# A change to a kernel

A Trainium2 kernel in raw Bass. Each change is traced through the code before it is run; then its result is given, and at the end why.

## The inputs

From the reference program:

~~~python
kernel_name = 'mk_flamingo_gated_d4_seqx_r8_309f21'
~~~

The reference program's inputs, by name, type and shape:

~~~text
x: float32 [2, 512, 128]
ctx_1024: float32 [2, 77, 128]
mask_Bx1xSxS2_if1: int32 [2, 1, 512, 77]
g_xattn: float32 [4]
g_ffn: float32 [4]
L0_xattn_w_sim: float32 [384]
L0_xattn_b_sim: float32 [1]
L0_xattn_W_qv: float32 [512, 128]
L0_xattn_b_qv: float32 [128]
L0_ffn_w1_shared: float32 [128, 512]
L0_ffn_w2_shared: float32 [512, 128]
L0_ffn_w1_routed: float32 [8, 128, 512]
L0_ffn_w2_routed: float32 [8, 512, 128]
L0_ffn_w_router: float32 [128, 8]
L1_xattn_Wq: float32 [128, 1024]
L1_xattn_Wk: float32 [128, 1024]
L1_xattn_Wv: float32 [128, 1024]
L1_xattn_Wo: float32 [1024, 128]
L1_ffn_w1: float32 [512, 128]
L1_ffn_b1: float32 [512]
L1_ffn_w2: float32 [128, 512]
L1_ffn_b2: float32 [128]
L2_xattn_Wq: float32 [128, 128]
L2_xattn_Wk: float32 [128, 128]
L2_xattn_Wv: float32 [128, 128]
L2_xattn_Wo: float32 [128, 128]
L2_xattn_bo: float32 [128]
L2_ffn_w_gate: float32 [512, 128]
L2_ffn_w_up: float32 [512, 128]
L2_ffn_w_down: float32 [128, 512]
L3_xattn_Wq: float32 [128, 128]
L3_xattn_bq: float32 [128]
L3_xattn_Wk: float32 [128, 128]
L3_xattn_bk: float32 [128]
L3_xattn_Wv: float32 [128, 128]
L3_xattn_bv: float32 [128]
L3_ffn_Wr: float32 [128, 8]
L3_ffn_br: float32 [8]
L3_ffn_W1: float32 [8, 128, 512]
L3_ffn_b1: float32 [8, 512]
L3_ffn_W2: float32 [8, 512, 128]
L3_ffn_b2: float32 [8, 128]
~~~

## The kernel

This version passes the check below. Parts that the changes do not touch are left out, as marked.

~~~python
from contextlib import ExitStack
import numpy as np
import concourse.bass as bass
from concourse import mybir
ALU = mybir.AluOpType
ACT = mybir.ActivationFunctionType
F32 = mybir.dt.float32
BF16 = mybir.dt.bfloat16
F32R = mybir.dt.float32r
I32 = mybir.dt.int32
U32 = mybir.dt.uint32
AX = mybir.AxisListType.X
RMAX = bass.bass_isa.ReduceOp.max
RADD = bass.bass_isa.ReduceOp.add
P = 128
B, SEQ, D = 2, 512, 128
TB = SEQ // P
T = B * TB
R = 77
E = 8
FF = 512
C = FF // P
H = 16
HR = H * R
CH = -(-HR // P)
HB = 512 // R
HEADS = [(h, min(h + HB, H)) for h in range(0, H, HB)]
DH1, DH2 = 64, D // H
# ... lines 29 to 34 left out
HALVES = [(h, min(h + 3, half + H // 2)) for half in (0, H // 2) for h in range(half, half + H // 2, 3)]
TCH = [(c, min(c + 4, CH)) for c in range(0, CH, 4)]
EPS = 1e-5
# ... lines 38 to 44 stand in the diff
        self.use = {k: (i % len(banks), i // len(banks)) for i, k in enumerate(keys)}
        assert len(self.use) == len(keys)
    def bank(self, key):
        return self.banks[self.use[key][0]]
    def full(self, key):
        return self.full_sems[self.use[key][0]]
    def free(self, key):
        return self.free_sems[self.use[key][0]]
# ... lines 53 to 56 left out
    def filled(self, key):
        return self.full(key), self.use[key][1] + 1
    def freed(self, key):
        return self.free(key), self.use[key][1] + 1
def bank_keys():
# ... lines 62 to 91 left out
    for layer in ("L1x", "L2x"):
        t += [("lnT", layer, b) for b in range(B)]
        for n in range(T):
            if layer == "L2x" and n < B:
# ... lines 96 to 122 stand in the diff
    with ctx:
        def sb(name, shape, dt=F32):
# ... lines 125 to 141 left out
        wo1 = sb("wo1", [P, H * DH1 // P, D])
# ... lines 143 to 146 left out
        w2x = sb("w2x", [P, 4, D])
# ... lines 148 to 151 left out
        wr3 = sb("wr3", [P, E])
        br3 = sb("br3", [1, E])
        b1_3 = sb("b1_3", [P, E, C])
        ident = sb("ident", [P, P])
        identb = sb("identb", [P, P], BF16)
        ones = sb("ones", [P, P])
        iota8 = sb("iota8", [P, E])
        iotaj = sb("iotaj", [P, NB])
        before = sb("before", [P, P], BF16)
        onesb = sb("onesb", [P, P], BF16)
        headmask = sb("headmask", [P, H])
        magic = sb("magic", [P, 1])
        G = sb("G", [P, 8])
# ... lines 165 to 167 left out
        m1 = sb("m1", [P, B, HR])
        n1 = sb("n1", [P, B, CH, D])
# ... lines 170 to 173 left out
        m3 = sb("m3", [P, B * R])
        cb3 = sb("cb3_row", [1, B * R])
        v3 = sb("v3", [R, B, D])
# ... lines 177 to 179 left out
        guq = sb("guq", [P, 2, FF], BF16)
        dq = sb("dq", [P, C, D], BF16)
        wstat = sb("wstat", [P, 8])
        wall = sb("wall", [P, 8])
        wsc = sb("wsc", [P, 20])
# ... lines 185 to 189 left out
        lnT = sb("lnT", [P, T, P])
        lnTf = lnT[:, :, :].rearrange("p t n -> p (t n)")
        att_all = sb("att_all", [P, B * TB * (R + P)])
        att = att_all[:, 0:B * TB * R].rearrange("p (b t r) -> p b t r", b=B, t=TB)
        attT = att_all[0:R, B * TB * R:].rearrange("r (b n) -> r b n", b=B)
# ... lines 195 to 215 left out
        hT = sb("hT", [P, 2, C, TB * P])
        acc = sb("acc", [P, B, TB, D])
        pmax = sb("pmax", [P, 4, H])
        psums = sb("psums", [P, 4, 2, H])
        xqb = sb("xqb", [P, T, D], BF16)
        xqT = sb("xqT", [P, T * P], BF16)
        hmax = sb("hmax", [P, B * C + 2])
        hall = sb("hall", [P, 2])
        tsc = sb("tsc", [P, 8, T])
        gub = sb("gub", [P, 2, FF], BF16)
        sum3 = sb("sum3", [P, B])
# ... lines 227 to 229 left out
        b1s = sb("b1s", [P, B, C])
        pr = sb("pr", [P, 3, HR])
# ... lines 232 to 239 stand in the diff
        b2s = wb0[0:1, :, :]
        mask = att_all[:, 0:B * TB * R].rearrange("p (n r) -> p n r", r=R).bitcast(I32)
        cw1 = hqT[0:R, 0, 0:B * D].rearrange("r (b d) -> r b d", b=B)
        q2T = hqT
        o2T = hqT
        w1s = prodT
        w2s = acc[:, :, :, :].rearrange("p b t d -> p b (t d)")
# ... lines 247 to 260 left out
        pr4 = [pr[:, 0, :], pr[:, 1, :], pr[:, 2, :], att_all[:, 0:HR]]
# ... lines 262 to 266 left out
        banks = [ctx.enter_context(nc.psum_tensor(f"bank{i}", [P, 512], F32)) for i in range(8)]
# ... lines 268 to 271 left out
        S = ring("S", banks[0:4], s_keys)
        TR = ring("T", banks[4:6], t_keys)
        O = ring("O", banks[6:8], o_keys)
# ... lines 275 to 279 left out
        def loaded(name):
            return ld_sem[name], 16 * DMAS[name]
# ... lines 282 to 302 left out
        ln_ready = sem("ln_ready")
        var_ready = sem("var_ready")
        rstd_ready = sem("rstd_ready")
        xq_ready = sem("xq_ready")
        att_exp = sem("att_exp")
        att_ready = sem("att_ready")
# ... lines 309 to 315 left out
        p_exp = sem("p_exp")
        p_recip = sem("p_recip")
# ... lines 318 to 323 left out
        tscale_ready = sem("tscale_ready")
        gscale_ready = sem("gscale_ready")
        gq_ready = sem("gq_ready")
        gub_ready = sem("gub_ready")
        pick_ready = sem("pick_ready")
        biased = sem("biased")
# ... lines 330 to 338 stand in the diff
            if n % TB == TB - 1:
                return O.filled((layer, n // TB))
            g = T * (layer == "L2x") + n
            return pT_used, g + 1 - g // TB
# ... lines 343 to 412 left out
        def _(pool):
# ... lines 414 to 426 left out
            pool.affine_select(out=ident[:, :], in_=ident[:, :], compare_op=ALU.not_equal, fill=1.0,
                               base=0, pattern=[[-1, P]], channel_multiplier=1).then_inc(const_ready, 1)
            pool.affine_select(out=headmask[:, :], in_=headmask[:, :], compare_op=ALU.is_ge, fill=0.0,
                               base=0, pattern=[[-DH2, H]], channel_multiplier=1).then_inc(pool_step, 1)
            pool.wait_ge(pool_step, 4)
            pool.affine_select(out=headmask[:, :], in_=headmask[:, :], compare_op=ALU.is_ge, fill=0.0,
                               base=DH2 - 1, pattern=[[DH2, H]], channel_multiplier=-1).then_inc(const_ready, 1)
            pool.wait_ge(const_ready, 2)
            pool.tensor_copy(identb[:, :], ident[:, :]).then_inc(const_ready, 1)
            pool.iota(iotaj[:, :], pattern=[[1, NB]], base=0, channel_multiplier=0,
                      allow_small_or_imprecise_dtypes=True).then_inc(const_ready, 1)
            pool.memset(onesb[:, :], 1.0).then_inc(pool_step, 1)
# ... lines 439 to 446 stand in the diff
            inverse_root("L0x")
            pool.memset(xs[:, :, :], 0.0).then_inc(pool_step, 1)
            pool.wait_ge(pool_step, 6)
            pool.iota(xs[:, :, D:W].bitcast(I32), pattern=[[P, NB], [0, W - D]], base=K2 * T * P,
# ... lines 451 to 454 left out
            def add_bias(layer, bias, gate):
# ... lines 456 to 460 left out
                for b in range(B):
                    rows = x[:, b * TB:b * TB + TB, :]
                    pool.wait_ge(*ln_done(layer, b))
                    pool.tensor_tensor(rows, rows, bias[:, :].unsqueeze(1).to_broadcast([P, TB, D]),
                                       ALU.add).then_inc(biased, 1)
            def weight_totals():
                pool.wait_ge(wstat_ready, 1)
                pool.partition_all_reduce(wall[:, 0:2], wstat[:, 0:2], P, RMAX)
# ... lines 469 to 474 stand in the diff
                                       ALU.mult).then_inc(p_ready, 1)
            pool.wait_ge(*loaded("l0x"))
            add_bias("L0x", bqv0, 0)
# ... lines 478 to 500 left out
            pool.wait_ge(*loaded("l2x"))
# ... lines 502 to 509 stand in the diff
                act.wait_ge(*ring_.filled(key))
                act.activation(dst, src, ACT.Copy).then_inc(ring_.free(key), 1)
            def copy_chunks(key, dst, c0, c1):
                bank = TR.bank(key)
                act.wait_ge(*TR.filled(key))
                full = min(c1, HR // P)
                ins = act.activation(dst[:, c0:full, :],
                                     bank[:, 0:(full - c0) * P].rearrange("p (c k) -> p c k", k=P), ACT.Copy)
                if full < c1:
                    ins = act.activation(dst[0:HR - full * P, full, :],
                                         bank[0:HR - full * P, (full - c0) * P:(full - c0 + 1) * P], ACT.Copy)
                ins.then_inc(TR.free(key), 1)
            def transposed(layer, b):
                copy_out(TR, ("lnT", layer, b), lnTf[:, b * SEQ:b * SEQ + SEQ], TR.bank(("lnT", layer, b))[:, :])
            def quantised(layer, b):
                copy_out(TR, ("xqT", layer, b), xqT[:, b * SEQ:b * SEQ + SEQ],
                         TR.bank(("xqT", layer, b))[:, :].bitcast(BF16)[:, 0:SEQ])
# ... lines 527 to 594 left out
            for j in range(NB):
# ... lines 596 to 598 left out
                act.wait_ge(*S.filled(key))
                if j >= 3:
                    act.wait_ge(*O.filled(("dn", j - 3)))
                act.activation(hb[:, j % 3, :, :], S.bank(key)[:, :].rearrange("p (c k) -> p c k", c=C),
# ... lines 603 to 633 stand in the diff
            for b in range(B):
                for c in range(C):
                    key = ("h1", b, c)
# ... lines 637 to 682 stand in the diff
                if ring_.reused(key):
                    pe.wait_ge(*ring_.freed_before(key))
                return ring_.bank(key)
            def transpose_rows(layer, b, rows=ln):
                key = ("lnT", layer, b)
                bank = acquire(TR, key)
                pe.wait_ge(*ln_done(layer, b))
                for t in range(TB):
                    ins = pe.transpose(bank[:, t * P:t * P + P], rows[:, b * TB + t, 0:D], ident[:, :])
                ins.then_inc(TR.full(key), 1)
            def transpose_quantised(layer, b):
                key = ("xqT", layer, b)
                bank = acquire(TR, key)[:, :].bitcast(BF16)
                pe.wait_ge(xq_ready, B * (layer == "L2f") + b + 1)
                for t in range(TB):
                    ins = pe.transpose(bank[:, t * P:t * P + P], xqb[:, b * TB + t, :], identb[:, :])
                ins.then_inc(TR.full(key), 1)
# ... lines 700 to 879 left out
            def attention(layer):
# ... lines 881 to 894 left out
                def weighted(n):
# ... lines 896 to 898 left out
                    pe.wait_ge(*TR.freed(("pT", layer, n, len(TCH) - 1)))
                    for c in range(CH):
                        k = min(P, HR - c * P)
                        w, v = prT[0:k, n % 2, c, :], (n1 if layer == "L1x" else v2)[0:k, n // TB, c, :]
# ... lines 903 to 915 stand in the diff
                    pe.matmul(bank[:, :], w2x[:, 0, :], lnTf[:, b * SEQ:b * SEQ + SEQ],
                              start=True, stop=True).then_inc(S.full(("q2", b)), 1)
                if layer == "L2x":
# ... lines 919 to 921 left out
                    pe.wait_ge(*S.freed(("q2", 0)))
# ... lines 923 to 929 left out
                else:
                    pe.wait_ge(*lnT_done("L1x", 1))
                scores(1)
                scores(2)
                for n in range(T):
                    pe.wait_ge(p_ready, T * (layer == "L2x") + n + 1)
                    for i, (c0, c1) in enumerate(TCH):
                        if i == len(TCH) - 1:
# ... lines 938 to 952 stand in the diff
            pe.wait_ge(wq_ready, 1)
            for b in range(B):
                pe.wait_ge(*TR.freed(("xqT", "L1f", b)))
                for c in range(C):
                    bank = acquire(S, ("h1", b, c))
                    pe.matmul(bank[:, :], fw1q[:, c * P:c * P + P], xqT[:, b * SEQ:b * SEQ + SEQ],
                              start=True, stop=True).then_inc(S.full(("h1", b, c)), 1)
            for b in range(B):
                bank = acquire(O, ("L1f", b))
                pe.wait_ge(hq_ready, b + 1)
                for t in range(TB):
                    n = b * TB + t
                    for c in range(C):
                        ins = pe.matmul(bank[:, t * D:t * D + D], hqb[:, c, n * P:n * P + P], fw2q[:, c, :],
# ... lines 967 to 1048 stand in the diff
            def step(ins):
                steps[0] += 1
                ins.then_inc(dve_step, 1)
                dve.wait_ge(dve_step, steps[0])
# ... lines 1053 to 1071 left out
            def bc(v, n):
                return v.unsqueeze(2).to_broadcast([P, v.shape[1], n])
# ... lines 1074 to 1084 left out
            def head_blocks():
                dve.wait_ge(*S.freed("kv2"))
                dve.wait_ge(const_ready, 6)
                for b in range(B):
                    m = headmask[:, :].unsqueeze(2).to_broadcast([P, H, R])
                    def blocks(w):
                        return kv2T[:, w, b * R:b * R + R].unsqueeze(1).to_broadcast([P, H, R])
# ... lines 1092 to 1103 stand in the diff
                dve.tensor_tensor(att[:, b, :, :], att[:, b, :, :], bc(asum[:, b, :], R), ALU.mult).then_inc(att_ready, 1)
            for b in range(B):
                softmax_in(("sim", b), b)
                dve.tensor_reduce(bat[:, b, 0:1], amax[:, b, :], AX, ALU.max).then_inc(bmax_ready, 1)
# ... lines 1108 to 1217 left out
            for j in range(NB):
# ... lines 1219 to 1221 left out
                dve.wait_ge(*O.filled(key))
                dve.tensor_copy(ysb[:, j % 4, :], O.bank(key)[:, 0:D]).then_inc(O.free(key), 1)
                if j == 2:
                    weight_stats()
                if j == 8:
                    weight_quantise()
# ... lines 1228 to 1264 stand in the diff
            step(dve.reciprocal(wsc[:, 8:9], wsc[:, 3:4]))
            for b in range(B):
# ... lines 1267 to 1269 left out
                dve.tensor_scalar(xqb[:, b * TB:b * TB + TB, :], q, MAGIC, None, ALU.subtract).then_inc(xq_ready, 1)
# ... lines 1271 to 1296 left out
            def finish_l2x(b):
                ts = slice(b * TB, b * TB + TB)
                dve.wait_ge(biased, B + 1 + b + 2)
                update(("o2", b), b, 2)
                normalise("L2f", b)
                dve.wait_ge(*ln_done("L2f", b))
                step(dve.tensor_reduce(tsc[:, 0, ts], ln[:, ts, :], AX, ALU.max, apply_absolute_value=True))
                step(dve.tensor_scalar(tsc[:, 0, ts], tsc[:, 0, ts], 1e-5, 1.0 / QP, ALU.max, ALU.mult))
                step(dve.reciprocal(tsc[:, 1, ts], tsc[:, 0, ts]))
                for t in range(TB):
                    n = b * TB + t
                    ins = dve.tensor_scalar(qtmp[:, b, t, :], ln[:, n, :], tsc[:, 1, n:n + 1], MAGIC, ALU.mult, ALU.add)
                step(ins)
# ... lines 1310 to 1359 stand in the diff
                                         ALU.add).then_inc(S.free(key), 1)
                dve.wait_ge(*S.freed(key))
                step(dve.max(top3[:, b, :], sc3[:, b, :]))
                step(dve.max_index(top3i[:, b, :], top3[:, b, :], sc3[:, b, :]))
                e = dve.value_load(top3i[0:1, b, 0:1], min_val=0, max_val=E - 1)
                dve.tensor_copy(w1s[:, b, :], ex_flat[:, bass.ds(e * (2 * FF), FF)])
# ... lines 1366 to 1376 stand in the diff
    f = {k: np.asarray(v) for k, v in i.items()}
# ... lines 1378 to 1414 left out
~~~

## The check

Each version is built for the chip and then run in the instruction-level simulator with its race detector on. The run must end, and the outputs must be finite and agree with the reference within bounds. A version can fail by a data race, a semaphore race, a deadlock, NaN or inf, wrong values, a read of memory that it has not written, or a refusal by the build. The simulator fills memory that was never written with NaN and refuses most reads of bytes that still belong to an earlier tile.

## Change 1, to the kernel above

~~~diff
--- before.py
+++ after.py
@@ -38,7 +38,8 @@
 MAGIC = 1.5 * 2.0 ** 23
 MASKED = -(2.0 ** 100)
 QP = 127.0
-LAYERS = ["L0x", "L0f", "L1x", "L1f", "L2x", "L2f", "L3x", "L3f"]
+LAYERS = ["L0x", "L0f", "L1x", "L1f", "L2x", "L2f"]
+LN = [(layer, b) for layer in LAYERS for b in range(B)] + [("L3x", 0), ("L3f", 0), ("L3x", 1), ("L3f", 1)]
 class Ring:
     def __init__(self, banks, full, free, keys):
         self.banks, self.full_sems, self.free_sems = banks, full, free
@@ -96,27 +97,27 @@
                 s.append(("q2", n))
             s += [(layer, n, i) for i in range(len(HEADS))]
         for n in range(T):
+            if layer == "L2x" and n == T - 1:
+                t.append(("xqT", "L2f", 0))
             t += [("pT", layer, n, i) for i in range(len(TCH))]
             if n % TB == 0:
                 o.append((layer, n // TB))
-            if n % TB == TB - 1 and layer == "L2x":
-                o.append(("o2", n // TB))
+            if n == TB - 1 and layer == "L2x":
+                o.append(("o2", 0))
         if layer == "L1x":
             t += [("xqT", "L1f", b) for b in range(B)]
             s += [("h1", b, c) for b in range(B) for c in range(C)]
             o += [("L1f", b) for b in range(B)]
-    t += [("xqT", "L2f", b) for b in range(B)]
-    s += [(w, n) for n in range(T) for w in ("gate", "up")]
-    t += [("guT", n) for n in range(T)]
-    o += [("L2f", b) for b in range(B)]
-    t += [("lnT", "L3x", b) for b in range(B)]
-    s += [("s3", b) for b in range(B)]
-    t += [("aT3", b) for b in range(B)]
-    o += [("L3x", b) for b in range(B)]
-    t += [("lnT", "L3f", b) for b in range(B)]
-    s += [("pick", b) for b in range(B)]
-    s += [("h3", b, c) for b in range(B) for c in range(C)]
-    o += [("L3f", b) for b in range(B)]
+    o += [("L2f", 0), ("o2", 1), ("L3x", 0), ("L2f", 1), ("L3x", 1), ("L3f", 0), ("L3f", 1)]
+    s += [(w, n) for n in range(TB + 2) for w in ("gate", "up")]
+    s += [("s3", 0)]
+    s += [(w, n) for n in range(TB + 2, T) for w in ("gate", "up")]
+    s += [("pick", 0), ("s3", 1)] + [("h3", 0, c) for c in range(C)]
+    s += [("pick", 1)] + [("h3", 1, c) for c in range(C)]
+    t += [("guT", n) for n in range(TB)]
+    t += [("xqT", "L2f", 1), ("lnT", "L3x", 0), ("guT", TB), ("guT", TB + 1), ("aT3", 0)]
+    t += [("guT", n) for n in range(TB + 2, T)]
+    t += [("lnT", "L3f", 0), ("lnT", "L3x", 1), ("aT3", 1), ("lnT", "L3f", 1)]
     return s, t, o
 def program(nc, a, out):
     ctx = ExitStack()
@@ -232,8 +233,12 @@
         prT = sb("prT", [P, 2, CH, P])
         kv1T = hT[:, :, :, :].rearrange("p n c k -> p (n c k)")[:, 0:2 * NK1 * B * R].rearrange(
             "p (w c r) -> p w c r", w=2, c=NK1)
-        silu = pr[:, :, 0:FF]
-        guf = prT[:, :, 0:C, :].rearrange("p n c k -> p n (c k)")
+        n1f = n1[:, :, :, :].rearrange("p b c d -> p (b c d)")
+        silu = n1f[:, 0:2 * FF].rearrange("p (n k) -> p n k", n=2)
+        guf = n1f[:, 2 * FF:4 * FF].rearrange("p (n k) -> p n k", n=2)
+        att3 = m1[:, :, :].rearrange("p b n -> p (b n)")[:, E * D:E * D + B * TB * R].rearrange(
+            "p (b t r) -> p b t r", b=B, t=TB)
+        attT3 = wo1[0:R, :, :].rearrange("r c d -> r (c d)").rearrange("r (b n) -> r b n", b=B)
         hqb = wkv1[:, :, :].rearrange("p w n -> p (w n)").bitcast(BF16).rearrange("p (c n) -> p c n", c=C)
         guT = hqb[:, :, :].rearrange("p c n -> p (c n)").rearrange("p (t c k) -> p t c k", t=T, c=C)
         qtmp = wqT1[:, :, :].rearrange("p (b t) d -> p b t d", b=B)
@@ -330,9 +335,9 @@
         x_final = sem("x_final")
         stored = sem("stored")
         def ln_done(layer, b):
-            return ln_ready, 2 * LAYERS.index(layer) + b + 1
+            return ln_ready, LN.index((layer, b)) + 1
         def var_done(layer, b):
-            return var_ready, 2 * LAYERS.index(layer) + b + 1
+            return var_ready, LN.index((layer, b)) + 1
         def lnT_done(layer, b):
             return TR.freed(("lnT", layer, b))
         def pT_read(layer, n):
@@ -439,8 +444,8 @@
             pool.wait_ge(pool_step, 5)
             pool.affine_select(out=before[:, :], in_=onesb[:, :], compare_op=ALU.is_ge, fill=0.0,
                                base=-1, pattern=[[1, P]], channel_multiplier=-1).then_inc(const_ready, 1)
-            def inverse_root(layer):
-                for b in range(B):
+            def inverse_root(layer, bs=range(B)):
+                for b in bs:
                     pool.wait_ge(*var_done(layer, b))
                     pool.tensor_tensor(rstd[:, b * TB:b * TB + TB], var[:, b, :], minus_half[:, :],
                                        ALU.pow).then_inc(rstd_ready, 1)
@@ -469,6 +474,8 @@
                 pool.partition_all_reduce(wall[:, 2:5], wstat[:, 2:5], P, RADD).then_inc(wall_ready, 1)
             def normalise(layer):
                 for n in range(T):
+                    if layer == "L2x" and n == T - 1:
+                        inverse_root("L2f", [0])
                     pool.wait_ge(p_recip, T * (layer == "L2x") + n + 1)
                     v = pr4[n % 4].rearrange("p (h r) -> p h r", h=H)
                     pool.tensor_tensor(v, v, psums[:, n % 4, 1, :].unsqueeze(2).to_broadcast([P, H, R]),
@@ -502,8 +509,10 @@
             inverse_root("L2x")
             add_bias("L2x", bo2, 2)
             normalise("L2x")
-            for layer in ("L2f", "L3x", "L3f"):
-                inverse_root(layer)
+            inverse_root("L2f", [1])
+            for b in range(B):
+                inverse_root("L3x", [b])
+                inverse_root("L3f", [b])
         @block.scalar
         def _(act):
             def copy_out(ring_, key, dst, src):
@@ -603,31 +612,26 @@
                                ACT.Silu).then_inc(S.free(key), 1)
             shared(1)
             transposed("L1x", 0)
-            def attention(layer, scale):
-                base = T * (layer == "L2x")
-                def exps(n):
-                    act.wait_ge(*S.freed((layer, n, len(HEADS) - 1)))
-                    act.activation(pr4[n % 4], pr4[n % 4], ACT.Exp, scale=scale).then_inc(p_exp, 1)
-                if layer == "L2x":
-                    for b in range(B):
-                        transposed("L2x", b)
-                        copy_out(S, ("q2", b), q2T[:, b, :], S.bank(("q2", b))[:, :])
-                exps(0)
-                for n in range(T):
-                    if n >= 2:
-                        act.wait_ge(*pT_read(layer, n - 2))
-                    for i, (c0, c1) in enumerate(TCH):
-                        if i == len(TCH) - 1 and n == 0:
-                            exps(1)
-                        if i == len(TCH) - 1 and n + 2 < T:
-                            exps(n + 2)
-                        copy_chunks(("pT", layer, n, i), prT[:, n % 2, :, :], c0, c1)
-                    if layer == "L2x" and n == TB:
-                        copy_out(O, ("L2x", 0), o2T[:, 0, :], O.bank(("L2x", 0))[:, :])
-                if layer == "L2x":
-                    copy_out(O, ("L2x", 1), o2T[:, 1, :], O.bank(("L2x", 1))[:, :])
+            def exps(layer, n):
+                act.wait_ge(*S.freed((layer, n, len(HEADS) - 1)))
+                act.activation(pr4[n % 4], pr4[n % 4], ACT.Exp,
+                               scale=(DH1 if layer == "L1x" else DH2) ** -0.5).then_inc(p_exp, 1)
+            def p_copy(layer, n, i):
+                if i == 0 and n >= 2:
+                    act.wait_ge(*pT_read(layer, n - 2))
+                copy_chunks(("pT", layer, n, i), prT[:, n % 2, :, :], *TCH[i])
+            def attention_tile(layer, n):
+                p_copy(layer, n, 0)
+                p_copy(layer, n, 1)
+                if n == 0:
+                    exps(layer, 1)
+                if n + 2 < T:
+                    exps(layer, n + 2)
+                p_copy(layer, n, 2)
             transposed("L1x", 1)
-            attention("L1x", DH1 ** -0.5)
+            exps("L1x", 0)
+            for n in range(T):
+                attention_tile("L1x", n)
             for b in range(B):
                 quantised("L1f", b)
             act.wait_ge(s1_ready, 1)
@@ -637,46 +641,89 @@
                     act.wait_ge(*S.filled(key))
                     act.activation(hT[:, b, c, :], S.bank(key)[:, :], ACT.Gelu, bias=wsc[:, 4 + c:5 + c],
                                    scale=wsc[:, 2:3]).then_inc(S.free(key), 1)
-            attention("L2x", DH2 ** -0.5)
-            quantised("L2f", 0)
-            for n in range(T + 2):
-                if n < T:
-                    act.wait_ge(tscale_ready, n // TB + 1)
-                    if n >= 2:
-                        act.wait_ge(*S.freed(("up", n - 2)))
-                    act.wait_ge(*S.filled(("gate", n)))
-                    act.activation(silu[:, n % 2, :], S.bank(("gate", n))[:, :], ACT.Silu,
-                                   scale=tsc[:, 2, n:n + 1]).then_inc(S.free(("gate", n)), 1)
-                if n == 1:
-                    quantised("L2f", 1)
-                if 1 <= n <= T:
-                    m = n - 1
-                    act.wait_ge(gscale_ready, m + 1)
-                    act.activation(guf[:, m % 2, :], guf[:, m % 2, :], ACT.Identity, bias=magic[:, :],
-                                   scale=tsc[:, 5, m:m + 1]).then_inc(gq_ready, 1)
+            def weighted_copy(b):
+                copy_out(O, ("L2x", b), o2T[:, b, :], O.bank(("L2x", b))[:, :])
+            def gate_silu(n):
+                act.wait_ge(tscale_ready, n // TB + 1)
                 if n >= 2:
-                    m = n - 2
-                    copy_out(TR, ("guT", m), guT[:, m, :, :],
-                             TR.bank(("guT", m))[:, :].bitcast(BF16)[:, 0:FF].rearrange("p (c k) -> p c k", c=C))
-            for b in range(B):
-                transposed("L3x", b)
-            for b in range(B):
+                    act.wait_ge(*S.freed(("up", n - 2)))
+                act.wait_ge(*S.filled(("gate", n)))
+                act.activation(silu[:, n % 2, :], S.bank(("gate", n))[:, :], ACT.Silu,
+                               scale=tsc[:, 2, n:n + 1]).then_inc(S.free(("gate", n)), 1)
+            def gu_scale(m):
+                act.wait_ge(gscale_ready, m + 1)
+                act.activation(guf[:, m % 2, :], guf[:, m % 2, :], ACT.Identity, bias=magic[:, :],
+                               scale=tsc[:, 5, m:m + 1]).then_inc(gq_ready, 1)
+            def gu_copy(m):
+                copy_out(TR, ("guT", m), guT[:, m, :, :],
+                         TR.bank(("guT", m))[:, :].bitcast(BF16)[:, 0:FF].rearrange("p (c k) -> p c k", c=C))
+            def exp3(b):
                 act.wait_ge(*S.freed(("s3", b)))
-                act.activation(att[:, b, :, :], att[:, b, :, :], ACT.Exp, scale=D ** -0.5).then_inc(att_exp, 1)
-            for b in range(B):
-                copy_out(TR, ("aT3", b), attT[:, b, :], TR.bank(("aT3", b))[0:R, :])
-            for b in range(B):
+                act.activation(att3[:, b, :, :], att3[:, b, :, :], ACT.Exp, scale=D ** -0.5).then_inc(att_exp, 1)
+            def att3_copy(b):
+                copy_out(TR, ("aT3", b), attT3[:, b, :], TR.bank(("aT3", b))[0:R, :])
+            def transposed_sum(b):
                 key = ("lnT", "L3f", b)
                 act.wait_ge(*TR.filled(key))
                 act.activation(lnTf[:, b * SEQ:b * SEQ + SEQ], TR.bank(key)[:, :], ACT.Copy,
                                accum_out=sum3[:, b:b + 1]).then_inc(TR.free(key), 1)
-            for b in range(B):
+            def relu(b, c0, c1):
                 act.wait_ge(pick_ready, b + 1)
-                for c in range(C):
+                for c in range(c0, c1):
                     key = ("h3", b, c)
                     act.wait_ge(*S.filled(key))
                     act.activation(hT[:, b, c, :], S.bank(key)[:, :], ACT.Relu,
                                    bias=b1s[:, b, c:c + 1]).then_inc(S.free(key), 1)
+            for b in range(B):
+                transposed("L2x", b)
+                copy_out(S, ("q2", b), q2T[:, b, :], S.bank(("q2", b))[:, :])
+            exps("L2x", 0)
+            for n in range(T - 1):
+                attention_tile("L2x", n)
+                if n == TB:
+                    weighted_copy(0)
+            n = T - 1
+            quantised("L2f", 0)
+            gate_silu(0)
+            gate_silu(1)
+            p_copy("L2x", n, 0)
+            p_copy("L2x", n, 1)
+            gu_scale(0)
+            p_copy("L2x", n, 2)
+            gate_silu(2)
+            gu_scale(1)
+            gu_copy(0)
+            weighted_copy(1)
+            gate_silu(3)
+            gu_scale(2)
+            gu_copy(1)
+            gu_scale(3)
+            gu_copy(2)
+            gu_copy(3)
+            quantised("L2f", 1)
+            gate_silu(4)
+            gate_silu(5)
+            transposed("L3x", 0)
+            gu_scale(4)
+            gate_silu(6)
+            gu_scale(5)
+            gu_copy(4)
+            exp3(0)
+            gate_silu(7)
+            gu_scale(6)
+            gu_copy(5)
+            att3_copy(0)
+            gu_scale(7)
+            gu_copy(6)
+            gu_copy(7)
+            transposed_sum(0)
+            transposed("L3x", 1)
+            exp3(1)
+            relu(0, 0, 2)
+            att3_copy(1)
+            relu(0, 2, C)
+            transposed_sum(1)
+            relu(1, 0, C)
         @block.tensor
         def _(pe):
             def acquire(ring_, key):
@@ -903,13 +950,6 @@
                         l, r = (w, v) if layer == "L1x" else (v, w)
                         ins = pe.matmul(o, l, r, start=(c == 0), stop=(c == CH - 1))
                     ins.then_inc(O.full(key) if n % TB == TB - 1 else pT_used, 1)
-                def project(b):
-                    bank = acquire(O, ("o2", b))
-                    pe.wait_ge(*O.freed(("L2x", b)))
-                    for t in range(TB):
-                        o = bank[:, t * D:t * D + D]
-                        ins = pe.matmul(o, o2T[:, b, t * P:t * P + P], w2x[:, 3, :], start=True, stop=True)
-                    ins.then_inc(O.full(("o2", b)), 1)
                 def queries(b):
                     bank = acquire(S, ("q2", b))
                     pe.wait_ge(*lnT_done("L2x", b))
@@ -938,15 +978,91 @@
                             if n + 3 < T:
                                 scores(n + 3)
                             else:
+                                if layer == "L2x" and n == TB + 1:
+                                    project(0)
                                 weighted(n - 1)
                         transpose_chunks(("pT", layer, n, i), pr4[n % 4], c0, c1, ident)
-                    if layer == "L2x" and n == TB + 1:
-                        project(0)
                     if 1 <= n and n + 3 < T:
                         weighted(n - 1)
+                    if layer == "L2x" and n == T - 2:
+                        transpose_quantised("L2f", 0)
+                        gate_up(0)
+                        gate_up(1)
+                if layer == "L2x":
+                    gate_up(2)
                 weighted(T - 1)
-                if layer == "L2x":
-                    project(1)
+            def project(b):
+                bank = acquire(O, ("o2", b))
+                pe.wait_ge(*O.freed(("L2x", b)))
+                for t in range(TB):
+                    o = bank[:, t * D:t * D + D]
+                    ins = pe.matmul(o, o2T[:, b, t * P:t * P + P], w2x[:, 3, :], start=True, stop=True)
+                ins.then_inc(O.full(("o2", b)), 1)
+            def gate_up(n):
+                if n % TB == 0:
+                    pe.wait_ge(*TR.freed(("xqT", "L2f", n // TB)))
+                for w, name in enumerate(("gate", "up")):
+                    bank = acquire(S, (name, n))
+                    pe.matmul(bank[:, :], xqT[:, n * P:n * P + P], guq[:, w, :],
+                              start=True, stop=True).then_inc(S.full((name, n)), 1)
+            def transpose_gu(m):
+                bank = acquire(TR, ("guT", m))[:, :].bitcast(BF16)
+                pe.wait_ge(gub_ready, m + 1)
+                for c in range(C):
+                    ins = pe.transpose(bank[:, c * P:c * P + P], gub[:, m % 2, c * P:c * P + P], identb[:, :])
+                ins.then_inc(TR.full(("guT", m)), 1)
+            def down(m):
+                key = ("L2f", m // TB)
+                bank = acquire(O, key) if m % TB == 0 else O.bank(key)
+                pe.wait_ge(*TR.freed(("guT", m)))
+                for c in range(C):
+                    ins = pe.matmul(bank[:, m % TB * D:(m % TB + 1) * D], guT[:, m, c, :], dq[:, c, :],
+                                    start=(c == 0), stop=(c == C - 1))
+                if m % TB == TB - 1:
+                    ins.then_inc(O.full(key), 1)
+            def scores3(b):
+                bank = acquire(S, ("s3", b))
+                pe.wait_ge(*lnT_done("L3x", b))
+                pe.matmul(bank[:, 0:TB * R].rearrange("p (t r) -> p t r", t=TB), ones[0:1, :],
+                          cb3[:, b * R:b * R + R].unsqueeze(1).to_broadcast([1, TB, R]), start=True, stop=False)
+                for t in range(TB):
+                    ins = pe.matmul(bank[:, t * R:t * R + R], lnT[:, b * TB + t, :], m3[:, b * R:b * R + R],
+                                    start=False, stop=t == TB - 1)
+                ins.then_inc(S.full(("s3", b)), 1)
+            def transpose_att3(b):
+                bank = acquire(TR, ("aT3", b))
+                pe.wait_ge(att_ready, B + b + 1)
+                for t in range(TB):
+                    ins = pe.transpose(bank[0:R, t * P:t * P + P], att3[:, b, t, :], ident[:, :])
+                ins.then_inc(TR.full(("aT3", b)), 1)
+            def values3(b):
+                bank = acquire(O, ("L3x", b))
+                pe.wait_ge(*TR.freed(("aT3", b)))
+                for t in range(TB):
+                    ins = pe.matmul(bank[:, t * D:t * D + D], attT3[:, b, t * P:t * P + P], v3[:, b, :],
+                                    start=True, stop=True)
+                ins.then_inc(O.full(("L3x", b)), 1)
+            def pick(b):
+                bank = acquire(S, ("pick", b))
+                pe.wait_ge(*lnT_done("L3f", b))
+                pe.wait_ge(*loaded("l3f"))
+                pe.matmul(bank[0:1, 0:E], sum3[:, b:b + 1], wr3[:, :], start=True, stop=True).then_inc(S.full(("pick", b)), 1)
+            def last_up(b, c0, c1):
+                pe.wait_ge(pick_ready, b + 1)
+                for c in range(c0, c1):
+                    bank = acquire(S, ("h3", b, c))
+                    pe.matmul(bank[:, :], w1s[:, b, c * P:c * P + P], lnTf[:, b * SEQ:b * SEQ + SEQ],
+                              start=True, stop=True).then_inc(S.full(("h3", b, c)), 1)
+            def last_down(b):
+                bank = acquire(O, ("L3f", b))
+                pe.wait_ge(*S.freed(("h3", b, C - 1)))
+                pe.matmul(bank[:, :].rearrange("p (t d) -> p t d", t=TB), ones[0:1, :],
+                          b2s[:, b, :].unsqueeze(1).to_broadcast([1, TB, D]), start=True, stop=False)
+                for t in range(TB):
+                    for c in range(C):
+                        ins = pe.matmul(bank[:, t * D:t * D + D], hT[:, b, c, t * P:t * P + P], w2s[:, b, c * P:c * P + P],
+                                        start=False, stop=t == TB - 1 and c == C - 1)
+                ins.then_inc(O.full(("L3f", b)), 1)
             attention("L1x")
             for b in range(B):
                 transpose_quantised("L1f", b)
@@ -967,82 +1083,42 @@
                                         start=(c == 0), stop=(c == C - 1))
                 ins.then_inc(O.full(("L1f", b)), 1)
             attention("L2x")
-            transpose_quantised("L2f", 0)
-            for n in range(T + 3):
-                if n == 2:
-                    transpose_quantised("L2f", 1)
-                if n < T:
-                    if n % TB == 0:
-                        pe.wait_ge(*TR.freed(("xqT", "L2f", n // TB)))
-                    for w, name in enumerate(("gate", "up")):
-                        bank = acquire(S, (name, n))
-                        pe.matmul(bank[:, :], xqT[:, n * P:n * P + P], guq[:, w, :],
-                                  start=True, stop=True).then_inc(S.full((name, n)), 1)
-                if 2 <= n <= T + 1:
-                    m = n - 2
-                    bank = acquire(TR, ("guT", m))[:, :].bitcast(BF16)
-                    pe.wait_ge(gub_ready, m + 1)
-                    for c in range(C):
-                        ins = pe.transpose(bank[:, c * P:c * P + P], gub[:, m % 2, c * P:c * P + P], identb[:, :])
-                    ins.then_inc(TR.full(("guT", m)), 1)
-                if n >= 3:
-                    m = n - 3
-                    key = ("L2f", m // TB)
-                    bank = acquire(O, key) if m % TB == 0 else O.bank(key)
-                    pe.wait_ge(*TR.freed(("guT", m)))
-                    for c in range(C):
-                        ins = pe.matmul(bank[:, m % TB * D:(m % TB + 1) * D], guT[:, m, c, :], dq[:, c, :],
-                                        start=(c == 0), stop=(c == C - 1))
-                    if m % TB == TB - 1:
-                        ins.then_inc(O.full(key), 1)
-            for b in range(B):
-                transpose_rows("L3x", b)
-            for b in range(B):
-                bank = acquire(S, ("s3", b))
-                pe.wait_ge(*lnT_done("L3x", b))
-                pe.matmul(bank[:, 0:TB * R].rearrange("p (t r) -> p t r", t=TB), ones[0:1, :],
-                          cb3[:, b * R:b * R + R].unsqueeze(1).to_broadcast([1, TB, R]), start=True, stop=False)
-                for t in range(TB):
-                    ins = pe.matmul(bank[:, t * R:t * R + R], lnT[:, b * TB + t, :], m3[:, b * R:b * R + R],
-                                    start=False, stop=t == TB - 1)
-                ins.then_inc(S.full(("s3", b)), 1)
-            for b in range(B):
-                bank = acquire(TR, ("aT3", b))
-                pe.wait_ge(att_ready, B + b + 1)
-                for t in range(TB):
-                    ins = pe.transpose(bank[0:R, t * P:t * P + P], att[:, b, t, :], ident[:, :])
-                ins.then_inc(TR.full(("aT3", b)), 1)
-            for b in range(B):
-                bank = acquire(O, ("L3x", b))
-                pe.wait_ge(*TR.freed(("aT3", b)))
-                for t in range(TB):
-                    ins = pe.matmul(bank[:, t * D:t * D + D], attT[:, b, t * P:t * P + P], v3[:, b, :],
-                                    start=True, stop=True)
-                ins.then_inc(O.full(("L3x", b)), 1)
-            for b in range(B):
-                transpose_rows("L3f", b)
-            pe.wait_ge(*loaded("l3f"))
-            for b in range(B):
-                bank = acquire(S, ("pick", b))
-                pe.wait_ge(*lnT_done("L3f", b))
-                pe.matmul(bank[0:1, 0:E], sum3[:, b:b + 1], wr3[:, :], start=True, stop=True).then_inc(S.full(("pick", b)), 1)
-            for b in range(B):
-                pe.wait_ge(pick_ready, b + 1)
-                for c in range(C):
-                    bank = acquire(S, ("h3", b, c))
-                    pe.wait_ge(*lnT_done("L3f", b))
-                    pe.matmul(bank[:, :], w1s[:, b, c * P:c * P + P], lnTf[:, b * SEQ:b * SEQ + SEQ],
-                              start=True, stop=True).then_inc(S.full(("h3", b, c)), 1)
-            for b in range(B):
-                bank = acquire(O, ("L3f", b))
-                pe.wait_ge(*S.freed(("h3", b, C - 1)))
-                pe.matmul(bank[:, :].rearrange("p (t d) -> p t d", t=TB), ones[0:1, :],
-                          b2s[:, b, :].unsqueeze(1).to_broadcast([1, TB, D]), start=True, stop=False)
-                for t in range(TB):
-                    for c in range(C):
-                        ins = pe.matmul(bank[:, t * D:t * D + D], hT[:, b, c, t * P:t * P + P], w2s[:, b, c * P:c * P + P],
-                                        start=False, stop=t == TB - 1 and c == C - 1)
-                ins.then_inc(O.full(("L3f", b)), 1)
+            transpose_gu(0)
+            gate_up(3)
+            project(1)
+            down(0)
+            for m in range(1, TB):
+                transpose_gu(m)
+                down(m)
+            transpose_quantised("L2f", 1)
+            gate_up(4)
+            gate_up(5)
+            transpose_rows("L3x", 0)
+            scores3(0)
+            transpose_gu(4)
+            gate_up(6)
+            down(4)
+            transpose_gu(5)
+            gate_up(7)
+            transpose_att3(0)
+            down(5)
+            values3(0)
+            for m in range(6, T):
+                transpose_gu(m)
+                down(m)
+            transpose_rows("L3f", 0)
+            pick(0)
+            transpose_rows("L3x", 1)
+            scores3(1)
+            last_up(0, 0, 2)
+            transpose_att3(1)
+            last_up(0, 2, C)
+            values3(1)
+            last_down(0)
+            transpose_rows("L3f", 1)
+            pick(1)
+            last_up(1, 0, C)
+            last_down(1)
         @block.vector
         def _(dve):
             steps = [0]
@@ -1092,12 +1168,12 @@
                     dve.tensor_tensor(k2blk[:, b, :, :], blocks(0), m, ALU.mult)
                     dve.tensor_tensor(v2T[b].rearrange("p (h r) -> p h r", h=H), blocks(1), m,
                                       ALU.mult).then_inc(v2T_ready, 1)
-            def softmax_in(bank_key, b):
+            def softmax_in(bank_key, b, att=att):
                 v = S.bank(bank_key)[:, 0:TB * R].rearrange("p (t r) -> p t r", t=TB)
                 dve.wait_ge(*S.filled(bank_key))
                 step(dve.tensor_reduce(amax[:, b, :], v, AX, ALU.max))
                 dve.tensor_tensor(att[:, b, :, :], v, bc(amax[:, b, :], R), ALU.subtract).then_inc(S.free(bank_key), 1)
-            def softmax_out(b, count):
+            def softmax_out(b, count, att=att):
                 dve.wait_ge(att_exp, count)
                 step(dve.tensor_reduce(asum[:, b, :], att[:, b, :, :], AX, ALU.add))
                 step(dve.reciprocal(asum[:, b, :], asum[:, b, :]))
@@ -1228,37 +1304,38 @@
             add_shared(1)
             combine(0)
             combine(1)
-            def attention(layer, finish):
-                base = T * (layer == "L2x")
-                def less_max(n):
-                    if n >= 4:
-                        dve.wait_ge(*TR.filled(("pT", layer, n - 4, len(TCH) - 1)))
-                    for i, (h0, h1) in enumerate(HEADS):
-                        key = (layer, n, i)
-                        v = S.bank(key)[:, 0:(h1 - h0) * R].rearrange("p (h r) -> p h r", h=h1 - h0)
-                        dve.wait_ge(*S.filled(key))
-                        step(dve.tensor_reduce(pmax[:, n % 4, h0:h1], v, AX, ALU.max))
-                        dve.tensor_tensor(pr4[n % 4][:, h0 * R:h1 * R].rearrange("p (h r) -> p h r", h=h1 - h0), v,
-                                          bc(pmax[:, n % 4, h0:h1], R), ALU.subtract).then_inc(S.free(key), 1)
-                less_max(0)
-                for n in range(T):
+            def less_max(layer, n):
+                if n >= 4:
+                    dve.wait_ge(*TR.filled(("pT", layer, n - 4, len(TCH) - 1)))
+                for i, (h0, h1) in enumerate(HEADS):
+                    key = (layer, n, i)
+                    v = S.bank(key)[:, 0:(h1 - h0) * R].rearrange("p (h r) -> p h r", h=h1 - h0)
+                    dve.wait_ge(*S.filled(key))
+                    step(dve.tensor_reduce(pmax[:, n % 4, h0:h1], v, AX, ALU.max))
+                    dve.tensor_tensor(pr4[n % 4][:, h0 * R:h1 * R].rearrange("p (h r) -> p h r", h=h1 - h0), v,
+                                      bc(pmax[:, n % 4, h0:h1], R), ALU.subtract).then_inc(S.free(key), 1)
+            def sums(layer, n):
+                dve.wait_ge(p_exp, T * (layer == "L2x") + n + 1)
+                step(dve.tensor_reduce(psums[:, n % 4, 0, :], pr4[n % 4].rearrange("p (h r) -> p h r", h=H),
+                                       AX, ALU.add))
+                dve.reciprocal(psums[:, n % 4, 1, :], psums[:, n % 4, 0, :]).then_inc(p_recip, 1)
+            def attention(layer, tiles):
+                less_max(layer, 0)
+                for n in range(tiles):
                     if 1 <= n < T - 1:
-                        less_max(n + 1)
-                    dve.wait_ge(p_exp, base + n + 1)
-                    step(dve.tensor_reduce(psums[:, n % 4, 0, :], pr4[n % 4].rearrange("p (h r) -> p h r", h=H),
-                                           AX, ALU.add))
-                    dve.reciprocal(psums[:, n % 4, 1, :], psums[:, n % 4, 0, :]).then_inc(p_recip, 1)
+                        less_max(layer, n + 1)
+                    sums(layer, n)
                     if n == 0:
-                        less_max(1)
-                finish(0)
-                finish(1)
+                        less_max(layer, 1)
             def finish_l1x(b):
                 update(("L1x", b), b, 1)
                 normalise("L1f", b)
                 dve.wait_ge(*ln_done("L1f", b))
                 step(dve.tensor_reduce(hmax[:, 2 * b:2 * b + 1], ln[:, b * TB:b * TB + TB, :].rearrange("p t d -> p (t d)"),
                                        AX, ALU.max, apply_absolute_value=True))
-            attention("L1x", finish_l1x)
+            attention("L1x", T)
+            finish_l1x(0)
+            finish_l1x(1)
             dve.tensor_tensor(hmax[:, B * C:B * C + 1], hmax[:, 0:1], hmax[:, 2:3], ALU.max).then_inc(amax_ready, 1)
             dve.wait_ge(amax_all, 1)
             step(dve.tensor_scalar(wsc[:, 3:4], hall[:, 0:1], 1e-6, 1.0 / QP, ALU.max, ALU.mult))
@@ -1310,50 +1387,39 @@
                 dve.tensor_scalar(xqb[:, ts, :], qtmp[:, b, :, :], MAGIC, QP, ALU.subtract, ALU.min).then_inc(xq_ready, 1)
                 dve.tensor_scalar(tsc[:, 3, ts], tsc[:, 0, ts], wsc[:, 15:16], None, ALU.mult)
                 dve.tensor_scalar(tsc[:, 2, ts], tsc[:, 0, ts], wsc[:, 14:15], None, ALU.mult).then_inc(tscale_ready, 1)
-            attention("L2x", finish_l2x)
-            def down_update(m):
-                key = ("L2f", m // TB)
-                ins = dve.scalar_tensor_tensor(x[:, m, :], O.bank(key)[:, m % TB * D:(m % TB + 1) * D], tsc[:, 6, m:m + 1],
-                                               x[:, m, :], ALU.mult, ALU.add)
-                return ins
-            for n in range(T + 1):
-                if n < T:
-                    dve.wait_ge(*S.filled(("up", n)))
-                    dve.wait_ge(*S.freed(("gate", n)))
-                    g = guf[:, n % 2, :]
-                    if n >= 2:
-                        dve.wait_ge(gub_ready, n - 1)
-                    dve.scalar_tensor_tensor(g, S.bank(("up", n))[:, :], tsc[:, 3, n:n + 1], silu[:, n % 2, :],
-                                             ALU.mult, ALU.mult).then_inc(S.free(("up", n)), 1)
-                    dve.wait_ge(*S.freed(("up", n)))
-                    step(dve.tensor_reduce(tsc[:, 4, n:n + 1], g, AX, ALU.max, apply_absolute_value=True))
-                    step(dve.tensor_scalar(tsc[:, 4, n:n + 1], tsc[:, 4, n:n + 1], 1e-5, 1.0 / QP, ALU.max, ALU.mult))
-                    dve.reciprocal(tsc[:, 5, n:n + 1], tsc[:, 4, n:n + 1]).then_inc(gscale_ready, 1)
-                if n >= 1:
-                    m = n - 1
-                    if m >= 2:
-                        dve.wait_ge(*TR.filled(("guT", m - 2)))
-                    dve.wait_ge(gq_ready, m + 1)
-                    dve.tensor_scalar(gub[:, m % 2, :], guf[:, m % 2, :], MAGIC, QP, ALU.subtract,
-                                      ALU.min).then_inc(gub_ready, 1)
-            step(dve.tensor_scalar(tsc[:, 6, :], tsc[:, 4, :], wsc[:, 16:17], G[:, 6:7], ALU.mult, ALU.mult))
-            for b in range(B):
-                key = ("L2f", b)
+            def gate_up(n):
+                dve.wait_ge(*S.filled(("up", n)))
+                dve.wait_ge(*S.freed(("gate", n)))
+                g = guf[:, n % 2, :]
+                if n >= 2:
+                    dve.wait_ge(gub_ready, n - 1)
+                dve.scalar_tensor_tensor(g, S.bank(("up", n))[:, :], tsc[:, 3, n:n + 1], silu[:, n % 2, :],
+                                         ALU.mult, ALU.mult).then_inc(S.free(("up", n)), 1)
+                dve.wait_ge(*S.freed(("up", n)))
+                step(dve.tensor_reduce(tsc[:, 4, n:n + 1], g, AX, ALU.max, apply_absolute_value=True))
+                step(dve.tensor_scalar(tsc[:, 4, n:n + 1], tsc[:, 4, n:n + 1], 1e-5, 1.0 / QP, ALU.max, ALU.mult))
+                dve.reciprocal(tsc[:, 5, n:n + 1], tsc[:, 4, n:n + 1]).then_inc(gscale_ready, 1)
+            def gu_round(m):
+                if m >= 2:
+                    dve.wait_ge(*TR.filled(("guT", m - 2)))
+                dve.wait_ge(gq_ready, m + 1)
+                dve.tensor_scalar(gub[:, m % 2, :], guf[:, m % 2, :], MAGIC, QP, ALU.subtract,
+                                  ALU.min).then_inc(gub_ready, 1)
+            def finish_l2f(b):
+                key, ts = ("L2f", b), slice(b * TB, b * TB + TB)
+                step(dve.tensor_scalar(tsc[:, 6, ts], tsc[:, 4, ts], wsc[:, 16:17], G[:, 6:7], ALU.mult, ALU.mult))
                 dve.wait_ge(*O.filled(key))
                 for m in range(b * TB, b * TB + TB):
-                    ins = down_update(m)
+                    ins = dve.scalar_tensor_tensor(x[:, m, :], O.bank(key)[:, m % TB * D:(m % TB + 1) * D],
+                                                   tsc[:, 6, m:m + 1], x[:, m, :], ALU.mult, ALU.add)
                 ins.then_inc(O.free(key), 1)
                 dve.wait_ge(*O.freed(key))
                 normalise("L3x", b)
-            for b in range(B):
-                softmax_in(("s3", b), b)
-            for b in range(B):
-                softmax_out(b, B + b + 1)
-            for b in range(B):
+            def finish_l3x(b):
                 update(("L3x", b), b, 3)
                 normalise("L3f", b)
-            dve.wait_ge(*loaded("l3f"))
-            for b in range(B):
+            def pick(b):
+                dve.wait_ge(*loaded("l3f"))
                 key = ("pick", b)
                 dve.wait_ge(*S.filled(key))
                 dve.scalar_tensor_tensor(sc3[:, b, :], S.bank(key)[0:1, 0:E], 1.0 / SEQ, br3[:, :], ALU.mult,
@@ -1366,11 +1432,47 @@
                 dve.tensor_copy(w2s[:, b, :], ex_flat[:, bass.ds(e * (2 * FF) + FF, FF)])
                 dve.tensor_copy(b2s[:, b, :], b2_flat[:, bass.ds(e * D, D)])
                 dve.tensor_copy(b1s[:, b, :], b1_flat[:, bass.ds(e * C, C)]).then_inc(pick_ready, 1)
-            for b in range(B):
+            def finish_l3f(b):
                 rows, key = x[:, b * TB:b * TB + TB, :], ("L3f", b)
                 dve.wait_ge(*O.filled(key))
                 dve.scalar_tensor_tensor(rows, O.bank(key)[:, :].rearrange("p (t d) -> p t d", t=TB), G[:, 7:8],
                                          rows, ALU.mult, ALU.add).then_inc(x_final, 1)
+            attention("L2x", TB + 1)
+            less_max("L2x", TB + 2)
+            sums("L2x", TB + 1)
+            less_max("L2x", TB + 3)
+            sums("L2x", TB + 2)
+            finish_l2x(0)
+            sums("L2x", TB + 3)
+            gate_up(0)
+            gate_up(1)
+            gu_round(0)
+            gate_up(2)
+            gu_round(1)
+            gate_up(3)
+            gu_round(2)
+            gu_round(3)
+            finish_l2x(1)
+            finish_l2f(0)
+            gate_up(4)
+            gate_up(5)
+            gu_round(4)
+            softmax_in(("s3", 0), 0, att3)
+            gate_up(6)
+            gu_round(5)
+            softmax_out(0, B + 1, att3)
+            gate_up(7)
+            gu_round(6)
+            gu_round(7)
+            finish_l3x(0)
+            finish_l2f(1)
+            pick(0)
+            softmax_in(("s3", 1), 1, att3)
+            softmax_out(1, B + 2, att3)
+            finish_l3f(0)
+            finish_l3x(1)
+            pick(1)
+            finish_l3f(1)
 def layout(i):
     def rows(w, n):
         return w.reshape(n, 128, -1).transpose(1, 0, 2)
~~~

### Trace

1. Hunks in order.
 - `LAYERS` loses L3x and L3f; a list `LN` now numbers the normalisations.
 - `bank_keys` reorders the O, S and T rings.
 - `silu`/`guf` move to `n1`; new `att3` sits in `m1` and `attT3` in `wo1`.
 - `ln_done`/`var_done` count by `LN.index`.
 - Pool runs `inverse_root("L2f", [0])` inside `normalise` at tile 7, then the others in a new order.
 - ACT, PE and DVE become lists of calls that interleave both batches through L2x, L2f, L3x and L3f.

2. Do the aliases fit? HR = 1232 and CH = 10. `n1` holds 2·10·128 = 2560 floats a partition; silu takes 0:1024 and guf 1024:2048. `m1` holds 2464; att3 covers 1024:1640. `wo1` holds 8·128 = 1024, so attT3 is 77 × 2 × 512. All fit. In printed code n1 is read by `weighted` only for L1x. Other aliases of n1, m1 and wo1, and the loads into them, are in left-out lines.

3. Why move them? `pr4[3]` is `att_all[:, 0:HR]` and tile 7 is live while gate 0 and 1 run. The old silu in `pr` and guf in `prT` would overlap tile 7; the new places do not.

4. `LN` order. DVE normalises L2f0 (`finish_l2x(0)`), L2f1, L3x0 (`finish_l2f(0)`), L3f0 (`finish_l3x(0)`), L3x1 (`finish_l2f(1)`), L3f1. LN ends ("L3x",0), ("L3f",0), ("L3x",1), ("L3f",1). Pool follows the same order. Counts 11 to 16 match. The body of DVE `normalise`, with its rstd wait, is left out.

5. S ring, four banks. Keys after the L2x scores: gate/up 0..5, s3 0, gate/up 6, 7, pick 0, s3 1, h3 0, pick 1, h3 1. PE issues gate_up 0..5, scores3(0), gate_up 6, 7, pick(0), scores3(1), last_up(0), pick(1), last_up(1): the same. `scores(7)` goes out at n = 4, ahead of gate 0 at the end of n = 6.

6. T ring, two banks. Keys: pT 6, xqT 0, pT 7 (three), guT 0..3, xqT 1, lnT L3x 0, guT 4, 5, aT3 0, guT 6, 7, lnT L3f 0, lnT L3x 1, aT3 1, lnT L3f 1. PE fills and ACT empties in exactly that order.

7. O ring, two banks: L2x0, o2 0, L2x1, L2f0, o2 1, L3x0, L2f1, L3x1, L3f0, L3f1. PE issues project(1) before down(0), against key order. Is that a fault? Semaphores are per bank: o2 1 shares only with L2x1, L2f0 only with o2 0. Within each bank the order holds.

8. Deadlock at n = 5. PE stops in `project(0)` for O.freed L2x0, which ACT gives after tile 4. ACT tile 4 needs pT 4 (already transposed), `exps(6)` (DVE less_max(6), needing scores 6 and pT 2) and weighted(3), which PE issued at the end of n = 4. None needs anything later on PE.

9. Tile 6 to 7. DVE runs less_max(7), sums(6), finish_l2x(0), sums(7). finish_l2x(0) needs o2 0 and Pool's root; Pool reaches it after p_recip 7, which sums(6) gave. PE's xqT waits xq_ready 2+0+1 = 3, and L1f gave two. ACT takes quantised, silu 0 and 1 before p_copy(7,0); PE issued gate_up 0 and 1 before waiting p_ready 8. ACT's gu_scale(0), between p_copy(7,1) and (7,2), needs DVE gate_up(0), whose inputs are up 0 and silu 0. It closes.

10. First batch of gate/up. PE: gate_up(2), weighted(7), transpose_gu(0), gate_up(3), project(1), down(0).
 - ACT gate_silu(2) waits up 0 freed, from DVE gate_up(0).
 - gu_copy(0) needs gub 1, from gu_round(0), from gu_scale(0).
 - gate_silu(3) needs gate_up(3), after transpose_gu(0).
 - DVE gate_up(3) waits gub_ready 2 and gate 3 freed; gu_scale(3) comes after it.
 No cycle appears.

11. Two-slot buffers. silu slot 0 is rewritten by gate_silu(2) after `S.freed(("up", 0))`. guf is rewritten by gate_up(2) after gub_ready 1. gub is rewritten by gu_round(2) after TR.filled guT 0. The rules are unchanged for 4..7.

12. Middle. PE: xqT 1, gate_up 4, 5, rows L3x0, scores3(0), gu 4, gate_up 6, down 4, gu 5, gate_up 7, att3 0, down 5, values3(0). s3 0 takes gate 4's bank, freed by silu 4; up 7 takes s3 0's, freed by softmax_in. DVE softmax_out(0) waits att_exp 3; the first layer gave two and exp3(0) gives the third, placed after gu_copy(4). PE gu 4 needs gub 5, from gu_scale(4), which precedes gate_silu(6). values3(0) needs L2f0 freed by finish_l2f(0), already past. It runs through.

13. Tail. pick(0) takes gate 6's bank, s3 1 takes up 6's, h3 (0,0) gate 7's, (0,1) up 7's, (0,2) pick 0's, (0,3) s3 1's. DVE frees pick 0, then s3 1, ahead of anything waiting for last_down(0). ACT relu(0,0,2) precedes att3_copy(1), as on PE. last_down(0) needs L2f1 freed, by finish_l2f(1). finish_l3f(0) then finish_l3x(1) match last_down(0) then transpose_rows(L3f,1). Last trip: L3f1 takes L3x1's bank, freed by finish_l3x(1).

14. Removed wait: `last_up` lost lnT_done L3f. pick(b) on the same queue holds that wait first, so lnTf for b is written. Overwrites: transposed_sum(0) on lnTf b=0 waits for a transpose that PE issues after scores3(0); the Trainium skill's TensorE page says matmuls complete in program order. The same holds for b = 1.

15. ln rows 0..3 under L3f0: update waits O.filled L3x0, downstream of the L3x0 transposes. o2T over q2T for b = 1 waits for weighted(7), after all scores. w1s/w2s for b = 0 are now live during softmax of batch 1; each is written only at index b, and no printed line in between touches prodT or acc. The body of `update` is left out.

16. Banks and accumulation. Down groups use disjoint columns of one bank; the PSUM page says a starting matmul clears bits, not data, so finished columns survive. DVE reads L2f only after O.filled, and PE reuses the bank only after O.free, so no two engines meet on one bank. Names: `project`, `gate_up` and others are defined before the calls that use them; `att=att` takes the outer view.

17. Weighing. All three ring orders match their engines, no cycle was found, and each slot has its wait. The riskiest new access is silu/guf in n1 and att3 in m1 beside unseen aliases or loads; printed readers of n1 end with L1x, before gate 0 through L2x. The forecast is that it passes.

Verdict before the run: it passes the check (chance of passing: 77 in 100).

### Result

The version passed the check. It also gave the right result on a Trainium2 chip.

## Why change 1 passed

A near version deadlocked:

~~~text
DeadlockException: Deadlock detected!
simulate(): machine quiescent with 6 timeline(s) still parked — deadlock:
  Core 0: PE is stuck at I-2822 (EventSemaphore, just before kernel.py:1059): O0_free (Sem114) is 19 and must be >= 20. Everything found on this core that adds to it has run; DVE I-3796 (TensorScalarPtr, kernel.py:1145) is the last in program order.
  Core 0: ACT is stuck at I-3967 (EventSemaphore, just after kernel.py:675): barrier_Pool_Activation_PE_DVE_SP_release (Sem97) is 0 and must be >= 1. PL I-3976 (EventSemaphore) would add 4, but comes 1 instruction after I-3975, where PL is stuck.
[cut]
~~~

From that version to this one:

~~~diff
--- before.py
+++ after.py
@@ -109,5 +109,5 @@
             s += [("h1", b, c) for b in range(B) for c in range(C)]
             o += [("L1f", b) for b in range(B)]
-    o += [("L2f", 0), ("o2", 1), ("L3x", 0), ("L2f", 1), ("L3f", 0), ("L3x", 1), ("L3f", 1)]
+    o += [("L2f", 0), ("o2", 1), ("L3x", 0), ("L2f", 1), ("L3x", 1), ("L3f", 0), ("L3f", 1)]
     s += [(w, n) for n in range(TB + 2) for w in ("gate", "up")]
     s += [("s3", 0)]
~~~

The order of the O ring is where this change could most easily have broken. The ring alternates two banks. `finish_l3f` ends in `.then_inc(x_final, 1)` and never adds to `O.free`, so an L3f entry must be the last user of its bank.

The passing line ends `("L2f", 1), ("L3x", 1), ("L3f", 0), ("L3f", 1)`. L3f 0 follows L2f 1 and L3f 1 follows L3x 1, so `last_down(1)` needs only the release of L3x 1. That release likely comes from `update`, whose body is left out.

The near version lists `("L3f", 0), ("L3x", 1), ("L3f", 1)`. L3f 0 then follows L3x 0, and L3f 1 follows L3f 0 in the same bank. PE therefore waits for a release of L3f 0 that no instruction makes. The message fits: `O0_free` "is 19 and must be >= 20", and everything that adds to it has run. The stuck acquire is likely that of `last_down(1)`, and the last adder likely the release of L3x 0. ACT, parked at a barrier release, is a consequence. The deciding rule, that each reuse of a bank needs its previous user's free increment, comes from the code and is confirmed by the message.

The trace in hindsight. The forecast was right. Step 13 decided it: "L3f1 takes L3x1's bank, freed by finish_l3x(1)". It did not note that `finish_l3f` frees nothing, and step 17 ranked the n1 and m1 aliases as the greater risk.

False: step 3, "The old silu in `pr`" overlapping tile 7. Tile 7 is `pr4[3]` in `att_all`, and its transposed copy is `prT[:, 1]`; the old silu slots lay in `pr4[0]` and `pr4[1]`, which tile 7 does not use. Old guf overlaps the transposed copy, and old `att` and `attT` overlap `pr4[3]`. Step 7, "o2 1 shares only with L2x1": that bank also holds L2x 0, L2f 1 and L3f 0; L2f 0's also holds L3x 0, L3x 1 and L3f 1. Step 9, "p_recip 7" is 15, and "p_ready 8" is 16.

Steps 2, 4 and 15 leaned on left-out lines; the pass settles their doubts for the simulator, and the chip gave the right result.

To carry over. When entries of a bank ring are reordered, list each bank's users in turn and check that every user with a successor increments the free semaphore. A final stage that signals only its store must remain last in its bank.
